# Per-part completion semaphores for the first-layer weight loads, and a new order for the early slots of the two-layer attention schedule

A Trainium2 kernel in raw Bass, reviewed for correctness before it was run.

## The reference

~~~python
import numpy as np
import jax
import jax.numpy as jnp
def _softmax(x, axis=-1):
    return jax.nn.softmax(x, axis=axis)
def _gelu(x):
    return jax.nn.gelu(x, approximate=True)
def _silu(x):
    return jax.nn.silu(x)
def _sigmoid(x):
    return jax.nn.sigmoid(x)
def _layernorm(x, axis=-1, eps=1e-5):
    m = jnp.mean(x, axis=axis, keepdims=True)
    v = jnp.var(x, axis=axis, keepdims=True)
    return (x - m) / jnp.sqrt(v + eps)
def _scatter_add(tgt, idx, src, axis=0):
    return tgt.at[idx].add(src)
def _segment_sum(src, seg, n):
    return jax.ops.segment_sum(src, seg, n)
kernel_name = 'mk_adj_preln_d2_adj_512_12f1bc'
def setup_inputs(seed: int = 0):
    np.random.seed(seed)
    _w = jnp.asarray
    def _rec_inputs():
        import jax
        import jax.numpy as jnp
        _gk = jax.random.key(seed)
        x = -0.0002928 + 1 * jax.random.normal(jax.random.fold_in(_gk, 1), (64, 256, 512), jnp.float32)
        _w = (1.0 + jnp.arange(256, dtype=jnp.float32)) ** -0.5
        _w = _w / _w.mean()
        _pij = jnp.clip(0.015625 * _w[:, None] * _w[None, :], 0.0, 1.0)
        _a = jax.random.uniform(jax.random.fold_in(_gk, 2), (256, 256)) < _pij
        _a = jnp.logical_or(_a, jnp.eye(256, dtype=bool))
        _af = _a.astype(jnp.float32)
        adj = _af
        return x, adj
    x, adj = _rec_inputs()
    def _L0_gnn_setup():
        import jax, jax.numpy as jnp
        import numpy as np
        B, N, D = (4, 2048, 512)
        H, HD = (8, 64)
        key = jax.random.key(seed)
        ks = jax.random.split(key, 6)
        x = jax.random.normal(ks[0], (B, N, D), dtype=jnp.float32)
        adj = (jax.random.uniform(ks[1], (N, N)) < 0.1).astype(jnp.float32)
        adj = jnp.maximum(adj, jnp.eye(N, dtype=jnp.float32))
        s = 0.02
        Wq = jax.random.normal(ks[2], (D, H * HD), dtype=jnp.float32) * s
        Wk = jax.random.normal(ks[3], (D, H * HD), dtype=jnp.float32) * s
        Wv = jax.random.normal(ks[4], (D, H * HD), dtype=jnp.float32) * s
        bq = jnp.zeros((H * HD,), dtype=jnp.float32)
        bk = jnp.zeros((H * HD,), dtype=jnp.float32)
        bv = jnp.zeros((H * HD,), dtype=jnp.float32)
        return {'x': x, 'adj': adj, 'Wq': Wq, 'bq': bq, 'Wk': Wk, 'bk': bk, 'Wv': Wv, 'bv': bv}
    _L0_gnn_all = _L0_gnn_setup()
    _L0_gnn_in = {k: v for k, v in _L0_gnn_all.items() if k in ('Wq', 'bq', 'Wk', 'bk', 'Wv', 'bv', )}
    del _L0_gnn_all
    def _L1_gnn_setup():
        import jax, jax.numpy as jnp
        import numpy as np
        B, N, D = (8, 2048, 512)
        key = jax.random.key(seed)
        k1, k2, k3, k4, k5 = jax.random.split(key, 5)
        neuron_states = jax.random.normal(k1, (B, N, D), dtype=jnp.float32)
        adjacency = jax.random.randint(k2, (N, N), 0, 2).astype(jnp.float32)
        scale = 1.0 / np.sqrt(D)
        Wq = jax.random.normal(k3, (D, D), dtype=jnp.float32) * scale
        Wk = jax.random.normal(k4, (D, D), dtype=jnp.float32) * scale
        Wv = jax.random.normal(k5, (D, D), dtype=jnp.float32) * scale
        return {'neuron_states': neuron_states, 'adjacency': adjacency, 'Wq': Wq, 'Wk': Wk, 'Wv': Wv}
    _L1_gnn_all = _L1_gnn_setup()
    _L1_gnn_in = {k: v for k, v in _L1_gnn_all.items() if k in ('Wq', 'Wk', 'Wv', )}
    del _L1_gnn_all
    return {
        "x": x,
        "adj": adj,
        "L0_gnn_Wq": _L0_gnn_in["Wq"],
        "L0_gnn_bq": _L0_gnn_in["bq"],
        "L0_gnn_Wk": _L0_gnn_in["Wk"],
        "L0_gnn_bk": _L0_gnn_in["bk"],
        "L0_gnn_Wv": _L0_gnn_in["Wv"],
        "L0_gnn_bv": _L0_gnn_in["bv"],
        "L1_gnn_Wq": _L1_gnn_in["Wq"],
        "L1_gnn_Wk": _L1_gnn_in["Wk"],
        "L1_gnn_Wv": _L1_gnn_in["Wv"],
    }
def reference(x, adj, L0_gnn_Wq, L0_gnn_bq, L0_gnn_Wk, L0_gnn_bk, L0_gnn_Wv, L0_gnn_bv, L1_gnn_Wq, L1_gnn_Wk, L1_gnn_Wv):
    import jax
    import jax.numpy as jnp
    def _L0_gnn_ref(x, adj, Wq, bq, Wk, bk, Wv, bv):
        import jax, jax.numpy as jnp
        import numpy as np
        B, N, D = (4, 2048, 512)
        H, HD = (8, 64)
        b, n, _ = x.shape
        q = (x @ Wq + bq).reshape(b, n, H, HD)
        k = (x @ Wk + bk).reshape(b, n, H, HD)
        v = (x @ Wv + bv).reshape(b, n, H, HD)
        scores = jnp.einsum('bihd,bjhd->bhij', q, k) / jnp.sqrt(jnp.float32(HD))
        mask = jnp.where(adj == 0, jnp.float32(-1000000000.0), jnp.float32(0.0))
        scores = scores + mask[None, None, :, :]
        weights = jax.nn.softmax(scores, axis=-1)
        out = jnp.einsum('bhij,bjhd->bihd', weights, v)
        return out.reshape(b, n, H * HD)
    def _L1_gnn_ref(neuron_states, adjacency, Wq, Wk, Wv):
        import jax, jax.numpy as jnp
        import numpy as np
        B, N, D = (8, 2048, 512)
        q = jnp.einsum('bnd,ed->bne', neuron_states, Wq)
        k = jnp.einsum('bnd,ed->bne', neuron_states, Wk)
        v = jnp.einsum('bnd,ed->bne', neuron_states, Wv)
        rel = jnp.einsum('bnd,bmd->bnm', q, k)
        rel = adjacency.T[None, :, :] * rel
        rel = rel / jnp.linalg.norm(rel, axis=2, keepdims=True)
        return jnp.einsum('bnm,bmd->bnd', rel, v)
    h = jnp.maximum(_layernorm(x, axis=-1), 0.0)
    x = x + _L0_gnn_ref(h, adj, L0_gnn_Wq, L0_gnn_bq, L0_gnn_Wk, L0_gnn_bk, L0_gnn_Wv, L0_gnn_bv)
    h = jnp.maximum(_layernorm(x, axis=-1), 0.0)
    x = x + _L1_gnn_ref(h, adj, L1_gnn_Wq, L1_gnn_Wk, L1_gnn_Wv)
    return x
_drawn_inputs = setup_inputs
def setup_inputs(seed=0):
    import zlib
    import numpy as np
    out = dict(_drawn_inputs(seed))
    spreads = {'L0_gnn_bq': (0.0, 0.8), 'L0_gnn_bk': (0.0, 0.8), 'L0_gnn_bv': (0.0, 0.1)}
    factors = {'L0_gnn_Wq': 3.16, 'L0_gnn_Wk': 2.961}
    for name, (base, spread) in spreads.items():
        noise = np.random.default_rng([zlib.crc32(name.encode()), seed]).standard_normal(out[name].shape)
        drawn = base * np.exp(spread * noise) if base else spread * noise
        out[name] = jnp.asarray(drawn.astype(out[name].dtype))
    for name, factor in factors.items():
        out[name] = (out[name] * factor).astype(out[name].dtype)
    return out
~~~

## The kernel before

This version failed with a semaphore race:

~~~text
SemaphoreRace: Activation (I-5154) waits for semaphore $106 w_loaded0 >= 16, which can be met by Activation (I-5136) (incremented it to 16) and also by Activation (I-5137) (incremented it to 32): on hardware the wait may pass after either.
~~~

~~~python
import concourse.bass as bass
from concourse import mybir
from contextlib import ExitStack
def adjacency_attention_two_layers(
    nc: bass.Bass,
    x: bass.AP,
    adj: bass.AP,
    wq0: bass.AP,
    bq0: bass.AP,
    wk0: bass.AP,
    bk0: bass.AP,
    wv0: bass.AP,
    bv0: bass.AP,
    wq1: bass.AP,
    wk1: bass.AP,
    wv1: bass.AP,
    out: bass.AP,
):
    fp32 = mybir.dt.float32
    fp16 = mybir.dt.float16
    ALU = mybir.AluOpType
    ACT = mybir.ActivationFunctionType
    GRAPHS, N, D = x.shape
    HEADS, HD = 8, 64
    P = 128
    PAIRS = GRAPHS // 2
    TOK = 2 * N
    TILES = TOK // P
    NT = N // P
    KT = D // P
    UNITS = 2 * HEADS
    EPS = 1e-5
    WS = 32.0
    QS = -WS * HD ** -0.5
    SCORE = -1.0 / (QS * WS * HD ** 0.5)
    MASK = 1.0e9 / SCORE
    SPLIT = ((0, 0), (0, 1), (1, 0))
    BIG = 3.0e38
    RING = 4
    SLOTS = [("v", 0, 0), ("rel", 1, 2), ("v", 1, 0), ("q", 0, 0), ("k", 0, 0), ("out", 0, 2), ("v", 2, 0),
             ("v", 3, 0), ("out", 1, 2), ("q", 1, 0), ("out", 2, 2), ("k", 1, 0), ("out", 3, 2), ("q", 2, 0),
             ("k", 2, 0), ("rv", 0, 1), ("rv", 1, 1), ("q", 3, 0), ("rv", 2, 1), ("rv", 3, 1), ("rq", 0, 1),
             ("rq", 1, 1), ("rq", 2, 1), ("rq", 3, 1), ("k", 3, 0), ("rel", 0, 1)]
    PERIOD = len(SLOTS)
    SCORED = [6, 13, 19, 26]
    MASKED = [6, 9, 13, 16, 19, 22, 26, 28]
    MULTIPLIED = [10, 11, 13, 14, 17, 18, 20, 21, 23, 24, 26, 27, 29, 30, 31, 32]
    BESIDE = {1: [("squares", 0, 2), ("rel_scale", 0, 2)],
              2: [("residual", 2, 1), ("rel_split", 0, 2)],
              4: [("squares", 1, 2), ("rel_scale", 1, 2)],
              5: [("rel_split", 1, 2)],
              8: [("residual", 3, 1)],
              9: [("ln1_stats", 0, 1), ("ln1_stats", 1, 1)],
              10: [("ln1_stats", 2, 1), ("ln1_stats", 3, 1), ("ln1_power", 0, 1)],
              12: [("ln1_scale", 0, 1), ("ln1_apply", 0, 1), ("ln1_split", 0, 1), ("ln1_apply", 1, 1),
                   ("ln1_split", 1, 1), ("ln1_apply", 2, 1), ("ln1_split", 2, 1), ("ln1_apply", 3, 1),
                   ("ln1_split", 3, 1), ("ln0_stats", 0, -1), ("ln0_stats", 1, -1)],
              13: [("ln0_stats", 2, -1), ("ln0_stats", 3, -1), ("ln0_power", 0, -1)],
              16: [("ln0_scale", 0, -1)],
              17: [("residual", 0, 0)],
              18: [("ln0_apply", 0, -1), ("ln0_split", 0, -1), ("ln0_apply", 1, -1), ("ln0_split", 1, -1)],
              21: [("ln0_apply", 2, -1), ("ln0_split", 2, -1)],
              23: [("residual", 1, 0)],
              24: [("ln0_apply", 3, -1), ("ln0_split", 3, -1)]}
    LOADS = {13: [("x_res", 0, 0), ("x_res", 1, 0)], 14: [("x_res", 2, 0), ("x_res", 3, 0)],
             1: [("x_in", 0, -1), ("x_in", 1, -1)], 2: [("x_in", 2, -1), ("x_in", 3, -1)]}
    def on(at, steps):
        return [(kind, n, slot // PERIOD) for slot, kind, n in steps if slot % PERIOD == at]
    FIRST = [(slot, 2 * j) for j, slot in enumerate(MASKED)]
    SECOND = [(slot + 1, 2 * j + 1) for j, slot in enumerate(MASKED)]
    BY_UNIT = sorted(FIRST + SECOND)
    ENDED = [slot + 1 for slot in MASKED[1::2]]
    def tensor_slot(at):
        return (on(at, [(slot, "scores", m) for m, slot in enumerate(SCORED)]) + [SLOTS[at]]
                + on(at, [(slot, "pv", n) for n, slot in enumerate(MULTIPLIED)]))
    def other_slot(at):
        steps = on(at, [(slot + 1, "norm", m) for m, slot in enumerate(MULTIPLIED[3::4])])
        kind, n, back = SLOTS[at - 1]
        before = [(kind, n, back + (at == 0))]
        if kind == "v":
            steps += before
        steps += on(at, [(slot, "mask", n) for slot, n in FIRST])
        if kind != "v":
            steps += before
        steps += on(at, [(slot - 1, "mask", n) for slot, n in SECOND])
        steps += on(at, [(slot + 1, "inverse", m) for m, slot in enumerate(ENDED)])
        steps += BESIDE.get(at, [])
        for slot, n in BY_UNIT:
            steps += on(at, [(slot, "exp", n), (slot, "split", n)])
        return steps + LOADS.get(at, [])
    TENSOR_PLAN = [step for at in range(PERIOD) for step in tensor_slot(at)]
    PLAN = [step for at in range(PERIOD) for step in other_slot(at)]
    TURNS = PAIRS + 2
    PROJECT = [(kind, n) for kind, n, _ in SLOTS if kind in ("q", "k", "v")]
    RELATE = [(kind, n) for back in (1, 2) for kind, n, b in SLOTS if b == back]
    HALVED = [st for st in RELATE if st[0] in ("rq", "rv")]
    NPC, NRC, NRH = len(PROJECT), len(RELATE), len(HALVED)
    REL_LAST = RELATE.index(("rel", 1)) + 1
    SETUP = [st for st in RELATE if st[0] in ("rq", "rv") or st == ("rel", 0)]
    NSETUP = len(SETUP)
    def pairs(plan):
        for turn in range(TURNS):
            for kind, n, back in plan:
                if kind in ("rv", "rq", "rel") and turn - back == -1 and (kind, n) in SETUP:
                    yield "setup_" + kind, n, turn - back
                elif 0 <= turn - back < PAIRS:
                    yield kind, n, turn - back
    KINDS = ("q", "k", "v", "rv", "rq", "rel", "out", "setup_rv", "setup_rq", "setup_rel")
    PRODUCTS = [step for step in pairs(TENSOR_PLAN) if step[0] in KINDS]
    BANKS = 3
    BANK = {step: i % BANKS for i, step in enumerate(PRODUCTS)}
    IN_BANK_BEFORE = dict(zip(PRODUCTS[BANKS:], PRODUCTS))
    def unit(u):
        return u // 4, (u % 4) // 2, u % 2
    xv = x.rearrange("(n g) (t p) d -> n p (g t) d", g=2, p=P)
    ov = out.rearrange("(n g) (t p) d -> n p (g t) d", g=2, p=P)
    ctx = ExitStack()
    with ctx:
        def sb(name, shape, dt=fp32):
            return ctx.enter_context(nc.sbuf_tensor(name, shape, dt))
        def bank(name, shape):
            return ctx.enter_context(nc.psum_tensor(name, shape, fp32))
        def sem(name):
            return ctx.enter_context(nc.semaphore(name))
        wq = sb("wq", [P, 2, KT, D], fp16)
        wk = sb("wk", [P, 2, KT, D], fp16)
        wv = sb("wv", [P, 2, KT, D], fp16)
        wm = sb("wm", [P, 2, KT, D], fp16)
        wvt = sb("wvt", [P, 2, KT, D], fp16)
        bq = sb("bq", [P, KT])
        bk = sb("bk", [P, KT])
        bv = sb("bv", [P, D])
        ident = sb("ident", [P, P])
        mask = sb("mask", [P, NT, N])
        adj_t = sb("adj_t", [P, NT, N])
        half = sb("half", [P, TILES])
        x_in = sb("x_in", [P, TILES, D])
        h = sb("h", [P, 2, D])
        h_halves = sb("h_halves", [P, TILES, 2, D], fp16)
        h0t = sb("h0t", [P, 2, 2, KT, TOK], fp16)
        q_st = sb("q_st", [P, KT, 2, TOK], fp16)
        k_st = sb("k_st", [P, KT, 2, TOK], fp16)
        v_sum = sb("v_sum", [P, 2, D])
        v = sb("v", [P, 2, 2, TILES, D], fp16)
        x_res = sb("x_res", [P, 2, TILES, D])
        masked = sb("masked", [P, 2, NT, N])
        neg_max = sb("neg_max", [P, 2, NT])
        probs = sb("probs", [P, 2, NT, N])
        halves = sb("halves", [P, RING, 2, NT * N], fp16)
        row_sum = sb("row_sum", [P, 2, TILES, 2])
        row_inv = sb("row_inv", [P, 2, TILES, 2])
        probs_t = sb("probs_t", [P, RING, 2, NT, NT, P], fp16)
        attn = sb("attn", [P, 2, TILES * 2, HD])
        h1t = sb("h1t", [P, 2, KT, TOK], fp16)
        rq = sb("rq", [P, 2, KT, TOK], fp16)
        rv = sb("rv", [P, 2, TILES, D], fp16)
        rel = sb("rel", [P, 2, NT, N])
        rel_halves = sb("rel_halves", [P, 2, 2, NT * N], fp16)
        rel_t = sb("rel_t", [P, 2, 2, NT, NT, P], fp16)
        sq_sum = sb("sq_sum", [P, 2, NT])
        sq_pow = sb("sq_pow", [P, 2, NT])
        sq_work = sb("sq_work", [P, NT])
        rel_inv = sb("rel_inv", [P, 2, NT])
        result = sb("result", [P, 2, D])
        adj_in = result[:, 0, :].rearrange("p (t n) -> p t n", t=NT)
        stats = sb("stats", [P, 2, TILES, 6])
        moments = sb("moments", [P, 2, TILES, 2])
        var = sb("var", [P, 2, TILES])
        guess = sb("guess", [P, 2, TILES])
        ln_work = sb("ln_work", [P, 2, TILES])
        rstd = sb("rstd", [P, 2, TILES])
        shift = sb("shift", [P, 2, TILES])
        S = [bank(f"S{i}", [P, NT, N]) for i in range(4)]
        O = bank("O", [P, TILES * 2, HD])
        B = [bank(f"B{i}", [P, TOK]) for i in range(BANKS)]
        x_loaded = [sem(f"x_loaded{t}") for t in range(TILES)]
        res_loaded = [sem(f"res_loaded{i}") for i in range(2)]
        w_loaded = [sem(f"w_loaded{i}") for i in range(6)]
        small_loaded = sem("small_loaded")
        adj_loaded = sem("adj_loaded")
        stored = [sem(f"stored{i}") for i in range(2)]
        consts_ready = sem("consts_ready")
        ident_zero = sem("ident_zero")
        w_high = sem("w_high")
        w_low = sem("w_low")
        scaled = sem("scaled")
        setup_product = sem("setup_product")
        setup_high = sem("setup_high")
        setup_done = sem("setup_done")
        p_product = sem("p_product")
        p_high = sem("p_high")
        p_done = sem("p_done")
        v_low = sem("v_low")
        scored = sem("scored")
        maxed = sem("maxed")
        exped = sem("exped")
        halved_high = sem("halved_high")
        halved_low = sem("halved_low")
        turned = [sem(f"turned{i}") for i in range(RING)]
        summed = sem("summed")
        inverted = sem("inverted")
        normed = sem("normed")
        residual = sem("residual")
        settled = sem("settled")
        r_product = sem("r_product")
        r_high = sem("r_high")
        r_done = sem("r_done")
        squared = sem("squared")
        rel_guess = sem("rel_guess")
        rel_steps = sem("rel_steps")
        rel_scale = sem("rel_scale")
        rel_high = sem("rel_high")
        rel_low = sem("rel_low")
        rel_turned = [sem(f"rel_turned{i}") for i in range(2)]
        ln_steps = [sem(f"ln_steps{i}") for i in range(2)]
        ln_var = [sem(f"ln_var{i}") for i in range(2)]
        ln_guess = [sem(f"ln_guess{i}") for i in range(2)]
        ln_scale = [sem(f"ln_scale{i}") for i in range(2)]
        ln_done = [sem(f"ln_done{i}") for i in range(2)]
        h_high = [sem(f"h_high{i}") for i in range(2)]
        h_low = [sem(f"h_low{i}") for i in range(2)]
        h_turned = [[sem(f"h_turned{i}_{t}") for t in range(TILES)] for i in range(2)]
        block = ctx.enter_context(nc.Block())
        def as_weight(buffer):
            return buffer[:, :, :, :].rearrange("p a k t -> p (a k t)").bitcast(fp32)\
                                     .rearrange("p (k t) -> p k t", k=KT)
        stage = [as_weight(rv), as_weight(rq), x_res[:, 1, :, :]]
        def need(eng, semaphore, value):
            if value > 0:
                eng.wait_ge(semaphore, value)
        @block.sync
        def _(sp):
            def turn_h(layer, n, pair):
                sp.wait_ge(h_low[layer], TILES * pair + n + 1)
                dst = h0t[:, pair % 2] if layer == 0 else h1t
                cols = dst[:, :, :, n * P:(n + 1) * P].rearrange("p a k t -> p (a k) t")
                sp.dma_start_transpose(cols, h_halves[:, n, :, :].rearrange("p a d -> p (a d)"))\
                    .then_inc(h_turned[layer][n], 16)
            for t in range(TILES):
                sp.dma_start(x_in[:, t, :], xv[0][:, t, :]).then_inc(x_loaded[t], 16)
            sp.dma_start(adj_in, adj.rearrange("(t p) n -> p t n", p=P)).then_inc(adj_loaded, 16)
            for n in range(TILES):
                turn_h(0, n, 0)
            for n, w in enumerate((wv1, wq1, wk1)):
                sp.wait_ge(w_low, 2 * n + 2)
                sp.dma_start(stage[n], w.rearrange("(t p) n -> p t n", p=P)).then_inc(w_loaded[3 + n], 16)
            for kind, n, p in pairs(PLAN):
                if kind == "x_in" and p > 0:
                    sp.wait_ge(ln_done[0], TILES * (p - 1) + n + 1)
                    sp.dma_start(x_in[:, n, :], xv[p][:, n, :]).then_inc(x_loaded[n], 16)
                elif kind == "x_res":
                    if p == 1 and n == 0:
                        sp.wait_ge(setup_done, NSETUP)
                    need(sp, r_done, NRC * (p - 2) + RELATE.index(("out", n)) + 1)
                    sp.dma_start(x_res[:, p % 2, n, :], xv[p][:, n, :]).then_inc(res_loaded[p % 2], 16)
                elif kind == "split":
                    sp.wait_ge(halved_low, UNITS * p + n + 1)
                    sp.dma_start_transpose(
                        probs_t[:, n % RING, :, :, :, :].rearrange("p h i j q -> p (h i j) q"),
                        halves[:, n % RING, :, :].rearrange("p h k -> p (h k)")).then_inc(turned[n % RING], 16)
                elif kind == "ln0_split" and p > 0:
                    need(sp, p_product, NPC * (p - 1))
                    turn_h(0, n, p)
                elif kind == "ln1_split":
                    if p > 0:
                        sp.wait_ge(r_product, NRC * (p - 1) + REL_LAST)
                    turn_h(1, n, p)
                elif kind == "rel_split":
                    sp.wait_ge(rel_low, 2 * p + n + 1)
                    need(sp, r_product, NRC * p)
                    sp.dma_start_transpose(
                        rel_t[:, n, :, :, :, :].rearrange("p h i j q -> p (h i j) q"),
                        rel_halves[:, n, :, :].rearrange("p h k -> p (h k)")).then_inc(rel_turned[n], 16)
                elif kind == "out":
                    sp.wait_ge(r_done, NRC * p + RELATE.index(("out", n)) + 1)
                    sp.dma_start(ov[p][:, n, :], result[:, n % 2, :]).then_inc(stored[n % 2], 16)
            for i in range(2):
                sp.wait_ge(stored[i], 16 * PAIRS * TILES // 2)
        @block.gpsimd
        def _(pool):
            nc.gpsimd.memset(ident[:, :], 0.0).then_inc(ident_zero, 1)
            nc.gpsimd.memset(half[:, :], -0.5).then_inc(consts_ready, 1)
            pool.wait_ge(ident_zero, 1)
            nc.gpsimd.affine_select(out=ident[:, :], in_=ident[:, :], compare_op=ALU.not_equal, fill=1.0,
                                    base=0, pattern=[[-1, P]], channel_multiplier=1).then_inc(consts_ready, 1)
            pool.wait_ge(consts_ready, 2)
            def ln_power(layer, count):
                pool.wait_ge(ln_var[layer], count)
                nc.gpsimd.tensor_tensor(guess[:, layer, :], var[:, layer, :], half[:, :],
                                        ALU.pow).then_inc(ln_guess[layer], 1)
            def h_low_half(layer, n, pair):
                pool.wait_ge(h_high[layer], TILES * pair + n + 1)
                nc.gpsimd.tensor_tensor(h_halves[:, n, 1, :], h[:, n % 2, :],
                                        h_halves[:, n, 0, :], ALU.subtract).then_inc(h_low[layer], 1)
            ln_power(0, 1)
            for n in range(TILES):
                h_low_half(0, n, 0)
            for kind, n, p in pairs(PLAN):
                if kind == "v":
                    pool.wait_ge(p_high, NPC * p + PROJECT.index((kind, n)) + 1)
                    nc.gpsimd.tensor_tensor(v[:, p % 2, 1, n, :], v_sum[:, n % 2, :], v[:, p % 2, 0, n, :],
                                            ALU.subtract).then_inc(v_low, 1)
                elif kind == "split":
                    pool.wait_ge(halved_high, UNITS * p + n + 1)
                    nc.gpsimd.tensor_tensor(halves[:, n % RING, 1, :],
                                            probs[:, n % 2, :, :].rearrange("p t n -> p (t n)"),
                                            halves[:, n % RING, 0, :], ALU.subtract).then_inc(halved_low, 1)
                elif kind == "ln0_power" and p > 0:
                    ln_power(0, p + 1)
                elif kind == "ln1_power":
                    ln_power(1, p + 1)
                elif kind == "ln0_split" and p > 0:
                    h_low_half(0, n, p)
                elif kind == "ln1_split":
                    h_low_half(1, n, p)
                elif kind == "residual":
                    if n == 0:
                        pool.wait_ge(res_loaded[p % 2], 16 * TILES * (p // 2 + 1))
                    pool.wait_ge(normed, KT * p + n + 1)
                    cols = x_res[:, p % 2, :, n * P:(n + 1) * P]
                    nc.gpsimd.tensor_tensor(cols, cols,
                                            attn[:, n % 2, :, :].rearrange("p (t e) d -> p t (e d)", e=2),
                                            ALU.add).then_inc(residual, 1)
                elif kind == "rel_scale":
                    pool.wait_ge(squared, 2 * p + n + 1)
                    nc.gpsimd.tensor_tensor(sq_pow[:, n, :], sq_sum[:, n, :], half[:, 0:NT],
                                            ALU.pow).then_inc(rel_guess, 1)
        @block.scalar
        def _(act):
            act.wait_ge(x_loaded[1], 16)
            for n, w in enumerate((wv0, wq0, wk0)):
                rows = w.rearrange("(t p) n -> p t n", p=P)
                for part in range(2):
                    ts = slice(2 * part, 2 * part + 2)
                    act.dma_start(stage[n][:, ts, :], rows[:, ts, :]).then_inc(w_loaded[n], 16)
            act.dma_start(bq[:, :], bq0.rearrange("(m p) -> p m", p=P),
                          allow_slow_non_contiguous=True).then_inc(small_loaded, 16)
            act.dma_start(bk[:, :], bk0.rearrange("(m p) -> p m", p=P),
                          allow_slow_non_contiguous=True).then_inc(small_loaded, 16)
            act.dma_start(bv[:, :], bv0.partition_broadcast(P)).then_inc(small_loaded, 16)
            def ln_apply(layer, src, n, pair, before, count):
                act.wait_ge(ln_scale[layer], pair + 1)
                if n >= 2:
                    act.wait_ge(h_low[layer], TILES * pair + n - 1)
                else:
                    need(act, before, count)
                nc.scalar.activation(h[:, n % 2, :], src[:, n, :], ACT.Relu, scale=rstd[:, layer, n:n + 1],
                                     bias=shift[:, layer, n:n + 1]).then_inc(ln_done[layer], 1)
            def h_high_half(layer, n, pair, before, count):
                act.wait_ge(ln_done[layer], TILES * pair + n + 1)
                need(act, before, count)
                nc.scalar.activation(h_halves[:, n, 0, :], h[:, n % 2, :],
                                     ACT.Copy).then_inc(h_high[layer], 1)
            def weight_high(n, w, scale):
                for part in range(2):
                    ts = slice(2 * part, 2 * part + 2)
                    act.wait_ge(w_loaded[n], 16 * (part + 1))
                    nc.scalar.activation(w[:, 0, ts, :], stage[n][:, ts, :], ACT.Copy, scale=scale).then_inc(w_high, 1)
            for n in range(2):
                ln_apply(0, x_in, n, 0, h_low[0], 0)
            for n in range(2):
                h_high_half(0, n, 0, h_turned[0][n], 0)
            weight_high(0, wv, WS)
            for n in range(2, 4):
                ln_apply(0, x_in, n, 0, h_low[0], 0)
            for n in range(2, 4):
                h_high_half(0, n, 0, h_turned[0][n], 0)
            weight_high(1, wq, QS)
            weight_high(2, wk, WS)
            act.wait_ge(scaled, 1)
            def setup_high_half(step, bank_):
                kind, n = step
                c = SETUP.index(step)
                if kind != "rel":
                    act.wait_ge(setup_product, c + 1)
                    dst = (wm if kind == "rq" else wvt)[:, 0, n, :]
                    nc.scalar.activation(dst, bank_[:, :], ACT.Copy, scale=WS).then_inc(setup_high, 1)
            for kind, n, p in pairs(PLAN):
                if kind in ("q", "k"):
                    c = PROJECT.index((kind, n))
                    act.wait_ge(p_product, NPC * p + c + 1)
                    if p > 0:
                        act.wait_ge(scored, UNITS * (p - 1) + 4 * n + 4)
                    dst, b = (q_st, bq) if kind == "q" else (k_st, bk)
                    nc.scalar.activation(dst[:, n, 0, :], B[BANK[kind, n, p]][:, :], ACT.Identity,
                                         bias=b[:, n:n + 1]).then_inc(p_high, 1)
                elif kind == "v":
                    need(act, summed, UNITS * (p - 1))
                    act.wait_ge(p_done, NPC * p + PROJECT.index((kind, n)) + 1)
                    nc.scalar.activation(v[:, p % 2, 0, n, :], v_sum[:, n % 2, :], ACT.Copy).then_inc(p_high, 1)
                elif kind == "exp":
                    m, g, e = unit(n)
                    act.wait_ge(maxed, UNITS * p + n + 1)
                    need(act, halved_low, UNITS * p + n - 1)
                    if n % 4 == 0:
                        need(act, inverted, KT * p + m - 1)
                    for i in range(NT):
                        ins = nc.scalar.activation(probs[:, n % 2, i, :], masked[:, n % 2, i, :], ACT.Exp,
                                                   bias=neg_max[:, n % 2, i:i + 1], scale=-1.0,
                                                   accum_out=row_sum[:, m % 2, g * NT + i, e:e + 1])
                    ins.then_inc(exped, 1)
                elif kind == "split":
                    act.wait_ge(exped, UNITS * p + n + 1)
                    need(act, summed, UNITS * p + n - RING + 1)
                    nc.scalar.activation(halves[:, n % RING, 0, :],
                                         probs[:, n % 2, :, :].rearrange("p t n -> p (t n)"),
                                         ACT.Copy).then_inc(halved_high, 1)
                elif kind in ("setup_rq", "setup_rv", "setup_rel"):
                    setup_high_half((kind[6:], n), B[BANK[kind, n, p]])
                elif kind in ("rq", "rv"):
                    c = RELATE.index((kind, n))
                    act.wait_ge(r_product, NRC * p + c + 1)
                    dst = (rq if kind == "rq" else rv)[:, 0, n, :]
                    nc.scalar.activation(dst, B[BANK[kind, n, p]][:, :], ACT.Copy).then_inc(r_high, 1)
                elif kind == "squares":
                    act.wait_ge(r_done, NRC * p + RELATE.index(("rel", n)) + 1)
                    need(act, rel_turned[n], 16 * p)
                    dump = rel_halves[:, n, :, :].rearrange("p a k -> p (a k)").bitcast(fp32)
                    for i in range(NT):
                        ins = nc.scalar.activation(dump[:, i * N:(i + 1) * N], rel[:, n, i, :], ACT.Square,
                                                   accum_out=sq_sum[:, n, i:i + 1])
                    ins.then_inc(squared, 1)
                elif kind == "rel_split":
                    act.wait_ge(rel_scale, 2 * p + n + 1)
                    act.wait_ge(squared, 2 * p + n + 1)
                    for i in range(NT):
                        ins = nc.scalar.activation(rel_halves[:, n, 0, i * N:(i + 1) * N], rel[:, n, i, :],
                                                   ACT.Copy, scale=rel_inv[:, n, i:i + 1])
                    ins.then_inc(rel_high, 1)
                elif kind == "ln0_apply" and p > 0:
                    ln_apply(0, x_in, n, p, h_low[p > 1], TILES * max(p - 2, 0) + n + 3)
                elif kind == "ln0_split" and p > 0:
                    h_high_half(0, n, p, h_turned[p > 1][n], 16 * max(p - 1, 1))
                elif kind == "ln1_apply":
                    ln_apply(1, x_res[:, p % 2, :, :], n, p, h_low[0], TILES * min(p + 1, PAIRS - 1) + n + 3)
                elif kind == "ln1_split":
                    h_high_half(1, n, p, h_turned[0][n], 16 * min(p + 2, PAIRS))
        @block.vector
        def _(dve):
            def settle():
                dve.sem_inc(settled, 1)
            def refine(value, y, work, result_, done, steps, base):
                nc.vector.tensor_tensor(work, y, value, ALU.mult).then_inc(steps, 1)
                dve.wait_ge(steps, base + 1)
                nc.vector.tensor_tensor(work, work, y, ALU.mult).then_inc(steps, 1)
                dve.wait_ge(steps, base + 2)
                nc.vector.tensor_scalar(work, work, -0.5, 1.5, ALU.mult, ALU.add).then_inc(steps, 1)
                dve.wait_ge(steps, base + 3)
                nc.vector.tensor_tensor(result_, y, work, ALU.mult).then_inc(done, 1)
            LN_STEPS = 6
            def ln_stats(layer, src, t, count):
                base = LN_STEPS * (count - 1)
                ins = nc.vector.bn_stats(stats[:, layer, t, :], src[:, t, :])
                if t < TILES - 1:
                    return
                ins.then_inc(ln_steps[layer], 1)
                dve.wait_ge(ln_steps[layer], base + 1)
                settle()
                for t in range(TILES):
                    ins = nc.vector.bn_aggr(moments[:, layer, t, :], stats[:, layer, t, :])
                ins.then_inc(ln_steps[layer], 1)
                dve.wait_ge(ln_steps[layer], base + 2)
                nc.vector.tensor_scalar(var[:, layer, :], moments[:, layer, :, 1], EPS, None,
                                        ALU.add).then_inc(ln_var[layer], 1)
            def ln_scales(layer, count):
                base = LN_STEPS * (count - 1)
                dve.wait_ge(ln_guess[layer], count)
                refine(var[:, layer, :], guess[:, layer, :], ln_work[:, layer, :], rstd[:, layer, :],
                       ln_steps[layer], ln_steps[layer], base + 2)
                dve.wait_ge(ln_steps[layer], base + LN_STEPS)
                nc.vector.scalar_tensor_tensor(shift[:, layer, :], moments[:, layer, :, 0], -1.0,
                                               rstd[:, layer, :], ALU.mult, ALU.mult).then_inc(ln_scale[layer], 1)
            for t in range(TILES):
                dve.wait_ge(x_loaded[t], 16)
                ln_stats(0, x_in, t, 1)
            ln_scales(0, 1)
            for n, (w, scale) in enumerate(((wv, WS), (wq, QS), (wk, WS))):
                for part in range(2):
                    ts = slice(2 * part, 2 * part + 2)
                    dve.wait_ge(w_high, 2 * n + part + 1)
                    nc.vector.scalar_tensor_tensor(w[:, 1, ts, :].rearrange("p t n -> p (t n)"),
                                                   stage[n][:, ts, :].rearrange("p t n -> p (t n)"), scale,
                                                   w[:, 0, ts, :].rearrange("p t n -> p (t n)"),
                                                   ALU.mult, ALU.subtract).then_inc(w_low, 1)
            dve.wait_ge(small_loaded, 48)
            for b, scale in ((bq, QS), (bk, WS), (bv, WS)):
                ins = nc.vector.tensor_scalar(b[:, :], b[:, :], scale, None, ALU.mult)
            dve.wait_ge(adj_loaded, 16)
            nc.vector.tensor_scalar(mask[:, :, :], adj_in, 0.0, MASK,
                                    ALU.is_equal, ALU.mult).then_inc(scaled, 1)
            dve.wait_ge(scaled, 1)
            def setup_low_half(step, bank_):
                kind, n = step
                c = SETUP.index(step)
                if kind == "rel":
                    dve.wait_ge(setup_product, c + 1)
                    nc.vector.tensor_copy(adj_t[:, :, :].rearrange("p t n -> p (t n)"),
                                          bank_[:, :]).then_inc(setup_done, 1)
                else:
                    dve.wait_ge(setup_high, c + 1 - (c > SETUP.index(("rel", 0))))
                    w = wm if kind == "rq" else wvt
                    nc.vector.scalar_tensor_tensor(w[:, 1, n, :], bank_[:, :], WS, w[:, 0, n, :],
                                                   ALU.mult, ALU.subtract).then_inc(setup_done, 1)
            for kind, n, p in pairs(PLAN):
                if kind in ("q", "k"):
                    c = PROJECT.index((kind, n))
                    dve.wait_ge(p_high, NPC * p + c + 1)
                    dst, b = (q_st, bq) if kind == "q" else (k_st, bk)
                    nc.vector.scalar_tensor_tensor(dst[:, n, 1, :], B[BANK[kind, n, p]][:, :], b[:, n:n + 1],
                                                   dst[:, n, 0, :], ALU.add, ALU.subtract).then_inc(p_done, 1)
                elif kind == "v":
                    c = PROJECT.index((kind, n))
                    dve.wait_ge(p_product, NPC * p + c + 1)
                    need(dve, v_low, TILES * p + n - 1)
                    nc.vector.tensor_tensor(v_sum[:, n % 2, :], B[BANK[kind, n, p]][:, :], bv[:, :],
                                            ALU.add).then_inc(p_done, 1)
                elif kind == "mask":
                    dve.wait_ge(scored, UNITS * p + n - n % 2 + 2)
                    need(dve, exped, UNITS * p + n - 1)
                    settle()
                    for i in range(NT):
                        ins = nc.vector.tensor_tensor_reduce(
                            out=masked[:, n % 2, i, :], in0=S[n % 4][:, i, :], in1=mask[:, i, :],
                            scale=SCORE, scalar=BIG, op0=ALU.add, op1=ALU.min,
                            accum_out=neg_max[:, n % 2, i:i + 1])
                    ins.then_inc(maxed, 1)
                elif kind == "inverse":
                    dve.wait_ge(exped, UNITS * p + 4 * n + 4)
                    nc.vector.reciprocal(row_inv[:, n % 2, :, :], row_sum[:, n % 2, :, :]).then_inc(inverted, 1)
                elif kind == "norm":
                    dve.wait_ge(summed, UNITS * p + 4 * n + 4)
                    dve.wait_ge(inverted, KT * p + n + 1)
                    need(dve, residual, KT * p + n - 1)
                    inv = row_inv[:, n % 2, :, :].rearrange("p t e -> p (t e)")
                    nc.vector.scalar_tensor_tensor(attn[:, n % 2, :, :], O[:, :, :], 1.0 / WS,
                                                   inv.unsqueeze(2).broadcast_to([P, TILES * 2, HD]),
                                                   ALU.mult, ALU.mult).then_inc(normed, 1)
                elif kind in ("setup_rq", "setup_rv", "setup_rel"):
                    setup_low_half((kind[6:], n), B[BANK[kind, n, p]])
                elif kind in ("rq", "rv"):
                    c = RELATE.index((kind, n))
                    dve.wait_ge(r_high, NRH * p + HALVED.index((kind, n)) + 1)
                    dst = rq if kind == "rq" else rv
                    nc.vector.tensor_tensor(dst[:, 1, n, :], B[BANK[kind, n, p]][:, :], dst[:, 0, n, :],
                                            ALU.subtract).then_inc(r_done, 1)
                elif kind == "rel":
                    c = RELATE.index((kind, n))
                    dve.wait_ge(r_product, NRC * p + c + 1)
                    need(dve, rel_low, 2 * (p - 1) + n + 1)
                    nc.vector.tensor_tensor(rel[:, n, :, :], B[BANK[kind, n, p]][:, :].rearrange("p (t n) -> p t n", t=NT),
                                            adj_t[:, :, :], ALU.mult).then_inc(r_done, 1)
                elif kind == "rel_split":
                    dve.wait_ge(rel_high, 2 * p + n + 1)
                    for i in range(NT):
                        cols = slice(i * N, (i + 1) * N)
                        ins = nc.vector.scalar_tensor_tensor(rel_halves[:, n, 1, cols], rel[:, n, i, :],
                                                             rel_inv[:, n, i:i + 1], rel_halves[:, n, 0, cols],
                                                             ALU.mult, ALU.subtract)
                    ins.then_inc(rel_low, 1)
                elif kind == "out":
                    c = RELATE.index((kind, n))
                    dve.wait_ge(r_product, NRC * p + c + 1)
                    need(dve, stored[n % 2], 16 * (2 * p + n // 2))
                    nc.vector.scalar_tensor_tensor(result[:, n % 2, :], B[BANK[kind, n, p]][:, :], 1.0 / WS,
                                                   x_res[:, p % 2, n, :], ALU.mult, ALU.add).then_inc(r_done, 1)
                elif kind == "rel_scale":
                    dve.wait_ge(rel_guess, 2 * p + n + 1)
                    refine(sq_sum[:, n, :], sq_pow[:, n, :], sq_work[:, :], rel_inv[:, n, :], rel_scale,
                           rel_steps, 6 * p + 3 * n)
                elif kind == "ln0_stats" and p > 0:
                    dve.wait_ge(x_loaded[n], 16 * (p + 1))
                    ln_stats(0, x_in, n, p + 1)
                elif kind == "ln0_scale" and p > 0:
                    ln_scales(0, p + 1)
                elif kind == "ln1_stats":
                    if n == 0:
                        dve.wait_ge(residual, KT * (p + 1))
                    ln_stats(1, x_res[:, p % 2, :, :], n, p + 1)
                elif kind == "ln1_scale":
                    ln_scales(1, p + 1)
        @block.tensor
        def _(pe):
            def product(dst, left, right, pairs):
                for n, (i, j) in enumerate(pairs):
                    ins = nc.tensor.matmul(dst, left(i), right(j), start=(n == 0), stop=(n == len(pairs) - 1))
                return ins
            over_features = [((h1_, k), (h2_, k)) for k in range(KT) for h1_, h2_ in SPLIT]
            def col(n, size=P):
                return slice(n * size, (n + 1) * size)
            pe.wait_ge(consts_ready, 2)
            def free_bank(kind, n, p):
                before = IN_BANK_BEFORE.get((kind, n, p))
                if before is None:
                    return
                kind, n, p = before
                if kind in ("q", "k", "v"):
                    pe.wait_ge(p_done, NPC * p + PROJECT.index((kind, n)) + 1)
                elif p < 0:
                    pe.wait_ge(setup_done, SETUP.index((kind[6:], n)) + 1)
                else:
                    pe.wait_ge(r_done, NRC * p + RELATE.index((kind, n)) + 1)
            def setup_chunk(step, dst):
                kind, n = step
                if kind == "rq":
                    if n == 0:
                        pe.wait_ge(w_loaded[4], 16)
                        pe.wait_ge(w_loaded[5], 16)
                    for k in range(KT):
                        ins = nc.tensor.matmul(dst[:, :], stage[1][:, k, col(n)], stage[2][:, k, :],
                                               start=(k == 0), stop=(k == KT - 1))
                elif kind == "rv":
                    if n == 0:
                        pe.wait_ge(w_loaded[3], 16)
                    for k in range(KT):
                        ins = nc.tensor.transpose(dst[:, col(k)], stage[0][:, k, col(n)], ident[:, :])
                else:
                    pe.wait_ge(adj_loaded, 16)
                    for i in range(NT):
                        for j in range(NT):
                            ins = nc.tensor.transpose(dst[:, i * N + j * P:i * N + (j + 1) * P],
                                                      adj_in[:, j, col(i)], ident[:, :])
                ins.then_inc(setup_product, 1)
            for kind, n, p in pairs(TENSOR_PLAN):
                if kind in ("q", "k", "v"):
                    c = PROJECT.index((kind, n))
                    dst = B[BANK[kind, n, p]]
                    free_bank(kind, n, p)
                    if p == 0 and n == 0:
                        pe.wait_ge(w_low, 2 * ("v", "q", "k").index(kind) + 2)
                    if kind == "v":
                        pe.wait_ge(h_turned[0][n], 16 * (p + 1))
                        ins = product(dst[:, :], lambda i: h0t[:, p % 2, i[0], i[1], col(n)],
                                      lambda j: wv[:, j[0], j[1], :], over_features)
                    else:
                        if ("v", TILES - 1) not in PROJECT[:c]:
                            for t in range(TILES):
                                pe.wait_ge(h_turned[0][t], 16 * (p + 1))
                        w = wq if kind == "q" else wk
                        ins = product(dst[:, :], lambda i: w[:, i[0], i[1], col(n)],
                                      lambda j: h0t[:, p % 2, j[0], j[1], :], over_features)
                    ins.then_inc(p_product, 1)
                elif kind == "scores":
                    pe.wait_ge(p_done, NPC * p + PROJECT.index(("k", n)) + 1)
                    need(pe, maxed, UNITS * p + 4 * n)
                    for g in range(2):
                        for i in range(NT):
                            for t, (hq, hk) in enumerate(SPLIT):
                                for e in range(2):
                                    own = col(e, HD)
                                    ins = nc.tensor.matmul(S[2 * g + e][:, i, :], q_st[own, n, hq, col(g * NT + i)],
                                                           k_st[own, n, hk, col(g, N)], start=(t == 0),
                                                           stop=(t == len(SPLIT) - 1))
                        ins.then_inc(scored, 2)
                elif kind == "pv":
                    m, g, e = unit(n)
                    if n in (0, 2):
                        pe.wait_ge(v_low, TILES * p + n + 2)
                    if n % 4 == 0:
                        need(pe, normed, KT * p + m)
                    pe.wait_ge(turned[n % RING], 16 * (p * UNITS // RING + n // RING + 1))
                    for i in range(NT):
                        ins = product(O[:, (g * NT + i) * 2 + e, :],
                                      lambda k: probs_t[:, n % RING, k[0], i, k[1], :],
                                      lambda k: v[:, p % 2, k[0], g * NT + k[1], col(2 * m + e, HD)],
                                      [((h1_, j), (h2_, j)) for j in range(NT) for h1_, h2_ in SPLIT])
                    ins.then_inc(summed, 1)
                elif kind in ("setup_rq", "setup_rv", "setup_rel"):
                    free_bank(kind, n, p)
                    setup_chunk((kind[6:], n), B[BANK[kind, n, p]])
                elif kind in ("rq", "rv", "rel", "out"):
                    c = RELATE.index((kind, n))
                    dst = B[BANK[kind, n, p]]
                    if p == 0 and c == 0:
                        pe.wait_ge(setup_done, NSETUP)
                    free_bank(kind, n, p)
                    if kind == "rq":
                        ins = product(dst[:, :], lambda i: wm[:, i[0], i[1], col(n)],
                                      lambda j: h1t[:, j[0], j[1], :], over_features)
                    elif kind == "rv":
                        pe.wait_ge(h_turned[1][n], 16 * (p + 1))
                        ins = product(dst[:, :], lambda i: h1t[:, i[0], i[1], col(n)],
                                      lambda j: wvt[:, j[0], j[1], :], over_features)
                    elif kind == "rel":
                        if n == 0:
                            pe.wait_ge(r_done, NRC * p + RELATE.index(("rq", KT - 1)) + 1)
                        for i in range(NT):
                            ins = product(dst[:, col(i, N)], lambda k: rq[:, k[0], k[1], col(n * NT + i)],
                                          lambda k: h1t[:, k[0], k[1], col(n, N)], over_features)
                    else:
                        g, i = n // NT, n % NT
                        if i == 0:
                            pe.wait_ge(rel_turned[g], 16 * (p + 1))
                            pe.wait_ge(r_done, NRC * p + RELATE.index(("rv", g * NT + NT - 1)) + 1)
                        ins = product(dst[:, :], lambda k: rel_t[:, g, k[0], i, k[1], :],
                                      lambda k: rv[:, k[0], g * NT + k[1], :],
                                      [((h1_, j), (h2_, j)) for j in range(NT) for h1_, h2_ in SPLIT])
                    ins.then_inc(r_product, 1)
_INS = ['x', 'adj', 'L0_gnn_Wq', 'L0_gnn_bq', 'L0_gnn_Wk', 'L0_gnn_bk', 'L0_gnn_Wv', 'L0_gnn_bv',
        'L1_gnn_Wq', 'L1_gnn_Wk', 'L1_gnn_Wv']
def kernel(**inputs):
    import numpy as _np
    import concourse.bacc as _bacc
    from concourse import mybir as _mybir
    from concourse.bass_utils import run_bass_kernel_spmd as _run
    nc = _bacc.Bacc("TRN2", target_bir_lowering=False, num_devices=1)
    arrays, args = {}, []
    for name in _INS:
        a = _np.ascontiguousarray(inputs[name])
        arrays[f"in_{name}_dram"] = a
        args.append(nc.dram_tensor(f"in_{name}_dram", a.shape, _mybir.dt.from_np(a.dtype), kind="ExternalInput").ap())
    shape = inputs['x'].shape
    args.append(nc.dram_tensor("out_0_dram", shape, _mybir.dt.float32, kind="ExternalOutput").ap())
    adjacency_attention_two_layers(nc, *args)
    r = _run(nc, [arrays], core_ids=[0])
    return r.results[0]["out_0_dram"]
~~~

## The change

Each first-layer weight arrives in two DMAs. Each half now gets its own semaphore, so the scalar engine can convert a half as soon as that half has landed; the second-layer weights keep one semaphore each, renumbered from zero. The slot table also brings the first query and key projections forward, ahead of most value projections, so that the first scores of a pair are ready sooner. The query projection that now runs first waits for all four transposed tiles, and later projections rely on that wait.

~~~diff
--- before.py
+++ after.py
@@ -36,9 +36,9 @@
     MASK = 1.0e9 / SCORE
     SPLIT = ((0, 0), (0, 1), (1, 0))
     BIG = 3.0e38
     RING = 4
-    SLOTS = [("v", 0, 0), ("rel", 1, 2), ("v", 1, 0), ("q", 0, 0), ("k", 0, 0), ("out", 0, 2), ("v", 2, 0),
+    SLOTS = [("v", 0, 0), ("q", 0, 0), ("rel", 1, 2), ("k", 0, 0), ("v", 1, 0), ("v", 2, 0), ("out", 0, 2),
              ("v", 3, 0), ("out", 1, 2), ("q", 1, 0), ("out", 2, 2), ("k", 1, 0), ("out", 3, 2), ("q", 2, 0),
              ("k", 2, 0), ("rv", 0, 1), ("rv", 1, 1), ("q", 3, 0), ("rv", 2, 1), ("rv", 3, 1), ("rq", 0, 1),
              ("rq", 1, 1), ("rq", 2, 1), ("rq", 3, 1), ("k", 3, 0), ("rel", 0, 1)]
     PERIOD = len(SLOTS)
@@ -174,9 +174,10 @@
         O = bank("O", [P, TILES * 2, HD])
         B = [bank(f"B{i}", [P, TOK]) for i in range(BANKS)]
         x_loaded = [sem(f"x_loaded{t}") for t in range(TILES)]
         res_loaded = [sem(f"res_loaded{i}") for i in range(2)]
-        w_loaded = [sem(f"w_loaded{i}") for i in range(6)]
+        w_part = [[sem(f"w_part{i}_{j}") for j in range(2)] for i in range(3)]
+        w_loaded = [sem(f"w_loaded{i}") for i in range(3)]
         small_loaded = sem("small_loaded")
         adj_loaded = sem("adj_loaded")
         stored = [sem(f"stored{i}") for i in range(2)]
         consts_ready = sem("consts_ready")
@@ -242,9 +243,9 @@
             for n in range(TILES):
                 turn_h(0, n, 0)
             for n, w in enumerate((wv1, wq1, wk1)):
                 sp.wait_ge(w_low, 2 * n + 2)
-                sp.dma_start(stage[n], w.rearrange("(t p) n -> p t n", p=P)).then_inc(w_loaded[3 + n], 16)
+                sp.dma_start(stage[n], w.rearrange("(t p) n -> p t n", p=P)).then_inc(w_loaded[n], 16)
             for kind, n, p in pairs(PLAN):
                 if kind == "x_in" and p > 0:
                     sp.wait_ge(ln_done[0], TILES * (p - 1) + n + 1)
                     sp.dma_start(x_in[:, n, :], xv[p][:, n, :]).then_inc(x_loaded[n], 16)
@@ -331,9 +332,9 @@
             for n, w in enumerate((wv0, wq0, wk0)):
                 rows = w.rearrange("(t p) n -> p t n", p=P)
                 for part in range(2):
                     ts = slice(2 * part, 2 * part + 2)
-                    act.dma_start(stage[n][:, ts, :], rows[:, ts, :]).then_inc(w_loaded[n], 16)
+                    act.dma_start(stage[n][:, ts, :], rows[:, ts, :]).then_inc(w_part[n][part], 16)
             act.dma_start(bq[:, :], bq0.rearrange("(m p) -> p m", p=P),
                           allow_slow_non_contiguous=True).then_inc(small_loaded, 16)
             act.dma_start(bk[:, :], bk0.rearrange("(m p) -> p m", p=P),
                           allow_slow_non_contiguous=True).then_inc(small_loaded, 16)
@@ -353,9 +354,9 @@
                                      ACT.Copy).then_inc(h_high[layer], 1)
             def weight_high(n, w, scale):
                 for part in range(2):
                     ts = slice(2 * part, 2 * part + 2)
-                    act.wait_ge(w_loaded[n], 16 * (part + 1))
+                    act.wait_ge(w_part[n][part], 16)
                     nc.scalar.activation(w[:, 0, ts, :], stage[n][:, ts, :], ACT.Copy, scale=scale).then_inc(w_high, 1)
             for n in range(2):
                 ln_apply(0, x_in, n, 0, h_low[0], 0)
             for n in range(2):
@@ -602,16 +603,16 @@
             def setup_chunk(step, dst):
                 kind, n = step
                 if kind == "rq":
                     if n == 0:
-                        pe.wait_ge(w_loaded[4], 16)
-                        pe.wait_ge(w_loaded[5], 16)
+                        pe.wait_ge(w_loaded[1], 16)
+                        pe.wait_ge(w_loaded[2], 16)
                     for k in range(KT):
                         ins = nc.tensor.matmul(dst[:, :], stage[1][:, k, col(n)], stage[2][:, k, :],
                                                start=(k == 0), stop=(k == KT - 1))
                 elif kind == "rv":
                     if n == 0:
-                        pe.wait_ge(w_loaded[3], 16)
+                        pe.wait_ge(w_loaded[0], 16)
                     for k in range(KT):
                         ins = nc.tensor.transpose(dst[:, col(k)], stage[0][:, k, col(n)], ident[:, :])
                 else:
                     pe.wait_ge(adj_loaded, 16)
@@ -631,9 +632,9 @@
                         pe.wait_ge(h_turned[0][n], 16 * (p + 1))
                         ins = product(dst[:, :], lambda i: h0t[:, p % 2, i[0], i[1], col(n)],
                                       lambda j: wv[:, j[0], j[1], :], over_features)
                     else:
-                        if ("v", TILES - 1) not in PROJECT[:c]:
+                        if (kind, n) == ("q", 0):
                             for t in range(TILES):
                                 pe.wait_ge(h_turned[0][t], 16 * (p + 1))
                         w = wq if kind == "q" else wk
                         ins = product(dst[:, :], lambda i: w[:, i[0], i[1], col(n)],
~~~

## The check

The check is the build for the chip, then a run in the instruction-level simulator with its race detector on. The run must end, and the outputs must be finite and agree with the reference within bounds. The ways it can end:

A. it passes
B. a data race: two accesses to the same memory (SBUF, PSUM or DRAM) that nothing orders, a PSUM bank conflict among them
C. a semaphore race: a wait that different increments can meet, or an increment or clear that is not ordered with a wait and can change what the wait sees
D. deadlock or hang: instructions wait on each other for ever, whether the build finds the cycle, the simulator stops, or the run times out
E. NaN or inf turns up in an output or on the way
F. wrong values: finite, but they differ from the reference by more than the check allows
G. a read of memory that was never written or still holds another tile's data, or an access out of bounds
H. the build refuses the kernel: no space, an operand or instruction that the hardware rules do not allow, or a check of the builder such as low-precision accumulation
I. the chip stops the program with an error

## The review, before the run

**Weight semaphores.** `w_part[n][part]` gets one DMA increment of 16, and `act.wait_ge(w_part[n][part], 16)` is its only wait. One increment can meet it, so the reported ambiguity is gone. `w_loaded[0..2]` each get one SP increment for wv1, wq1, wk1. `setup_chunk` waits on `[0]` for rv and on `[1]`, `[2]` for rq, which matches `stage[0]`, `stage[1]`, `stage[2]`.

SP reloads a stage only after `w_low` reaches 2, 4, 6. By then DVE has read both halves, and ACT before it through `w_high`. Three more semaphores make about 78; numbering seems to start near 100 (`w_loaded0` was $106 with six before it), so they end near 178 of 256.

**Counts after the reorder.** PROJECT is now v0 q0 k0 v1 v2 v3 q1 k1 q2 k2 q3 k3. PE increments `p_product` in that order. The other engines handle `SLOTS[at - 1]` one slot later, so `p_high` and `p_done` keep the same order and `c + 1` holds. RELATE is unchanged (14 steps, rel1 at index 9, `REL_LAST` 10). Each turn finishes rel1 and out0..3 of pair T-2 before rv0 of pair T-1, so `r_product` and `r_done` stay monotone per pair.

**h0t readiness.** `if (kind, n) == ("q", 0)` waits on all four `h_turned[0]`. q0 precedes every k and every other q, and v tiles wait on their own tile, so no projection reads an untransposed tile. At p = 0 the `w_low` waits are 2, 4, 6 for v0, q0, k0.

**PSUM banks.** S takes four banks, O one, B three. `IN_BANK_BEFORE` is rebuilt from the new order. q0 waits for k3, rel1 for rel0, k0 for v0, v1 for q0, v2 for rel1, out0 for k0; all are consumed in an earlier slot. DVE reads a q/k bank after ACT (`p_high`), so `p_done` covers both readers. `setup_rel` has key p = -1 in both plans.

**Deadlock, slots 0 to 8.**
- q0 is computed in PE slot 1 and handled in slot 2 between masks 14 and 15. Those need exp 12 and 13, from slots 0 and 1.
- rel1 is in PE slot 2 and DVE slot 3. squares 1 follows in slot 4, rel_split 1 in slot 5, and out2 needs it in slot 10.
- k0 finishes in slot 4, before scores0 in PE slot 6. `maxed >= 16p` is met by mask 15 in slot 2.
- norm 2 in slot 2 needs pv11 (PE slot 1); pv12 (PE slot 3) needs norm 2. norm 3 in slot 7 needs pv15 (PE slot 6).
- pv0 (slot 10) needs v1 low from slot 5; pv2 (slot 13) needs v3 low from slot 8.
- Split n needs pv n-4: splits 12 to 15 in slots 0 to 3 need pv8 to pv11, in PE slots 23, 24, 0, 1.

Every edge points backwards in one slot order, so no cycle appears.

**Buffer reuse.**
- `v_sum`: `v_low >= 4p + n - 1` frees the same-parity buffer.
- `q_st`/`k_st`: ACT waits for last pair's `scored`.
- `h1t`: SP waits for rel1 of the previous pair.
- `rel_halves`/`rel_t`: guarded by `rel_turned` and `r_product >= NRC * p`.
- `x_res[:, 1]` as stage: the p = 1 load waits `setup_done >= 9`.
- `h` and `h_halves` at pair 31: the `h_low[0]` and `h_turned[0]` waits are stale, but ACT has already waited on `r_product` of pair 30's rv, which follows `h_turned[1]`.

**Shared DMA semaphores.** `small_loaded` waits for its total of 48. `res_loaded` waits for full batches of 64, and the next batch is issued after that wait. `stored` and `turned` chain each DMA behind the previous one.

**Numerics and space.** Arithmetic is untouched by the change. Masked rows keep their diagonal, and scales cancel (`SCORE` = 1/1024). SBUF comes to about 204 KiB per partition, under the roughly 208 KiB that the Trainium skill's SBUF page gives as usable.

**Least trusted place.** The reordered slots 1 to 6, where projections of pair T interleave with the tail of pair T-1 and rel1 of pair T-2. The previous failure came early, so it is also no evidence for what runs later.

Chances: A 83%, B 4%, C 4%, D 4%, E 1%, F 2%, G 1%, H 1%, I 0%.

Forecast: A

## The result

The version passed the check.

## Why

**The weight semaphores.** The failed run is the deciding evidence. Its message names `w_loaded0 >= 16`, which either of two DMAs issued by Activation could meet. The Trainium skill's page "DMA: Bandwidth & Descriptors" says the same of hardware: when two DMAs in flight share a semaphore, early engine completions of the later one can fill the count of the earlier.

Now each half increments its own semaphore, `.then_inc(w_part[n][part], 16)`, and the only wait is `act.wait_ge(w_part[n][part], 16)`. One increment can meet each wait. Keeping `16 * (part + 1)` there would have left the second half waiting for 32 on a semaphore that stops at 16, which is a hang (not run).

The second-layer loads and their waits were renumbered together. SP writes `w_loaded[n]` for wv1, wq1, wk1. PE reads `w_loaded[0]` before `stage[0]`, and `[1]` and `[2]` before `stage[1]` and `stage[2]`. The stages are overwritten only after `sp.wait_ge(w_low, 2 * n + 2)`, behind both halves' readers.

**The transposed input.** q0 needs all four column tiles, and now runs before v1, v2 and v3. `if (kind, n) == ("q", 0)` waits for all four. PE issues in order, so k0 and every later projection inherit the wait. Without it nothing would order q0's reads in the first pair behind the transposes of tiles 1 to 3 (not run). The old condition would also have put this wait on q0, and again on k0.

The next pair increments the same semaphores, but cannot meet these waits early. ACT makes the next pair's high halves from slot 18 on. Before that it has waited for q1's product, which PE issues after v3's wait on `h_turned[0][n]`.

**Counts and banks.** PROJECT, BANK and `IN_BANK_BEFORE` are all derived from SLOTS. Each slot's product is handled one slot later in the plan that the other engines share, so `p_product`, `p_high` and `p_done` keep one order: v0 q0 k0 v1 v2 v3 q1 k1 q2 k2 q3 k3. With three banks, in a turn that has every product, v1 follows q0 in its bank and v2 follows rel1. `free_bank` waits for the matching `p_done` or `r_done`.

**Progress.** Two positions have little room.
- k0 sits at index 3, DVE finishes it in slot 4, and PE waits for it in slot 6, where `scores` is placed before that slot's product. With k0 at index 6, PE would wait for a result whose matmul it issues only afterwards (not run).
- rel1 sits at index 2, and DVE multiplies it in slot 3. `("squares", 1, 2), ("rel_scale", 1, 2)` belong to slot 4. With rel1 at index 4, DVE would reach `rel_scale` in slot 4 before it multiplies rel1 in slot 5. `rel_scale` needs Pool's guess, Pool needs ACT's squares, and ACT needs that multiply: a cycle (not run).

**Values.** The arithmetic is untouched; only the order of independent products changed.

**Not settled.** Two changes went in at once. No run shows whether the old slot order would have passed with the semaphore fix alone. The margin to the bounds and any gain in speed are not shown.

## On a chip

The pass leaves open the numerical agreement on silicon: the Trainium skill's page "ScalarE: Activation LUTs" reports a measured error of up to 165 ULP for `exp`, and nothing shown says whether the simulator reproduces that or the result of Pool's `ALU.pow`. DMA timing on a chip will also differ; that the waits tolerate this rests on the code and the race detector, with no chip run shown.

## The review in hindsight

The forecast was right. Two steps decided it. One was the count on the new semaphores: "One increment can meet it, so the reported ambiguity is gone." The other was the trace of slots 0 to 8, which placed k0, rel1, the masks and the norms in one order and found no edge pointing forwards. It also rightly refused to take the earlier, early failure as evidence for the rest of the program.

There is a real gap. The section "Shared DMA semaphores" covers `small_loaded`, `res_loaded`, `stored` and `turned`, but not `x_loaded`, `rel_turned`, `h_turned[1]` or `h_turned[0]`. Every pair increments the last of these, and the change moved q0's waits on it and dropped k0's. Under "h0t readiness" the review showed that the data is present, but not that the next pair's transpose cannot meet the same wait, which is the class of fault just repaired. ACT's wait for q1's product before its slot-18 work closes that point.

The remark "Every edge points backwards in one slot order" is also wider than the edges listed, which leave out, for example, the residual and layer-norm steps. The change did not move those.

## What to carry to other kernels

When a load is split into several DMAs that are awaited one by one, give each its own semaphore, and change the wait value along with it: a cumulative threshold larger than all that the private semaphore receives never arrives. When a schedule table is reordered, find for each moved step its consumer's slot, and the steps within that slot that run before it, since the room may be a slot or two. Where a moved step becomes the first reader of a shared buffer, make sure that the full wait stands at or before it, and check that the next trip's increments cannot meet the same wait.
